# A change to a kernel

A Trainium2 kernel in raw Bass. Each change is traced through the code before it is run; then its result is given, and at the end why.

## The inputs

From the reference program:

~~~python
kernel_name = 'mk_gnn_ffn_d1_gnn_r8_9b7e7c'
~~~

The reference program's inputs, by name, type and shape:

~~~text
x: float32 [1250, 768]
src: int32 [21250]
dst: int32 [21250]
L0_gnn_W1: float32 [1024, 768]
L0_gnn_att_src1: float32 [8, 128]
L0_gnn_att_dst1: float32 [8, 128]
L0_gnn_b1: float32 [1024]
L0_gnn_W2: float32 [768, 1024]
L0_gnn_att_src2: float32 [1, 768]
L0_gnn_att_dst2: float32 [1, 768]
L0_gnn_b2: float32 [768]
L0_ffn_fc1_w: float32 [384, 768]
L0_ffn_fc1_b: float32 [384]
L0_ffn_fc2_w: float32 [768, 384]
L0_ffn_fc2_b: float32 [768]
L0_ffn_gate_pair: float32 [6, 2, 768]
L0_ffn_atom_in_w: float32 [5, 384, 768]
L0_ffn_atom_in_b: float32 [5, 384]
L0_ffn_atom_out_w: float32 [5, 768, 384]
L0_ffn_atom_out_b: float32 [5, 768]
L0_ffn_balance_bias: float32 [6, 2]
~~~

## The kernel

This version passes the check below. Parts that the changes do not touch are left out, as marked.

~~~python
from contextlib import ExitStack
import concourse.bass as bass
from concourse import mybir
F32 = mybir.dt.float32
F32R = mybir.dt.float32r
F16 = mybir.dt.float16
I32 = mybir.dt.int32
ACT = mybir.ActivationFunctionType
ALU = mybir.AluOpType
RMAX = bass.bass_isa.ReduceOp.max
N, D = 1250, 768
H, C = 8, 128
HC = H * C
FH = 384
NE = 21250
NP = 125
NT = N // NP
NG = NT // 2
GW = 2 * NP
# ... lines 20 to 22 left out
SUB = 5
NW = NT * SUB
WD = N // NW
# ... lines 26 to 29 left out
KD, KC, KF = D // 128, HC // 128, FH // 128
HALF = D // 2
NCLS, NATOM = 6, 5
TOK = 32
QW = D // 4
UNIT0, PIECE = 256, 128
UNITS = [range(0, 8), range(8, NATOM * KF)]
SLOPE = 0.2
EPS = 1e-16
LN_EPS = 1e-5
# ... lines 40 to 45 stand in the diff
TBANK = [0, 1, 6, 7, 0]
TFREE = [0, -3, -2, -1, 1]
ATOM_SRC = [(0, 3), (0, 4), (1, 3), (1, 4), (2, 3), (2, 4)]
# ... lines 49 to 51 left out
    engine.nop(nofuse=True)
def freed(engine, semaphore, value):
    if not (isinstance(value, int) and value <= 0):
        engine.wait_ge(semaphore, value)
# ... lines 56 to 60 left out
def gnn_ffn_kernel(nc, x, src_cols, dst_cols, dst_rows, W1, W1T, as1T, ad1T, b1c, W2, W2T, as2T, ad2T,
                   b2, fc1T, fc1b, fc2T, fc2b, gate_pair, atom_inT, atom_inb, atom_outT, atom_outb,
                   balance, out):
    h1_d = nc.dram_tensor("h1_scratch", (N, HC), F32).ap()
    row_d = nc.dram_tensor("src_logit_rows", (H, 2, N), F32).ap()
    lc_d = nc.dram_tensor("log_count_scratch", (N, N), F32).ap()
    ctx = ExitStack()
    with ctx:
        def sb(name, shape, dt=F32, where=ctx):
            return where.enter_context(nc.sbuf_tensor(name, shape, dt))
        def sem(name):
            return ctx.enter_context(nc.semaphore(name))
        ident = sb("ident", [128, 128])
        zeros16 = sb("zeros16", [NP, 128], F16)
        att1 = sb("att1", [C, 2, H])
        att2 = sb("att2", [128, 2, KD])
        attz = sb("attz", [C, H, 2 * H])
        watt1 = sb("watt1", [128, KD, 2 * H])
        watt2 = sb("watt2", [128, KC, 2])
        nad1 = sb("nad1", [NP, H, NT])
        nad2 = sb("nad2", [NP, NT])
        b1_sb = sb("b1_sb", [C, H])
        fc1b_sb = sb("fc1b_sb", [128, KF])
# ... lines 84 to 89 stand in the diff
        w_ctx.close()
        w_ctx = ExitStack()
        w2n_sb = sb("w2n_sb", [128, KD, HC], F32, w_ctx)
        w_ctx.close()
        w_ctx = ExitStack()
        atom_w = [sb(f"atom_w{i}", [128, KD * FH], F32, w_ctx) for i in range(2)]
# ... lines 96 to 111 left out
        pad0 = sb("pad0", [NP, 6 * N], F32, early)
# ... lines 113 to 140 left out
        LC = sb("LC", [NP, NT, N])
        p1 = ExitStack()
        iota2 = sb("iota2", [CE, SUB * NP, 2], F16, p1)
        gcol = sb("gcol", [CE, COLS], F32, p1)
        r16 = sb("r16", [CE, COLS], F16, p1)
        g16 = [sb(f"g16_{p}", [CE, COLS], F16, p1) for p in range(2)]
        hotk = [sb(f"hotk{w}", [CE, TRIP, NP, 2], F16, p1) for w in range(SUB)]
        hotr = [sb(f"hotr{w}", [CE, TRIP, GW, 2], F16, p1) for w in range(SUB)]
        LCw = [sb(f"LCw{p}", [NP, SUB * GW], F32, p1) for p in range(2)]
        stats = [sb(f"stats{p}", [NP, 2, 6], F32, p1) for p in range(2)]
        mv = [sb(f"mv{p}", [NP, 2], F32, p1) for p in range(2)]
        var = [sb(f"var{p}", [NP, 1], F32, p1) for p in range(2)]
        rstd = [sb(f"rstd{p}", [NP, 1], F32, p1) for p in range(2)]
# ... lines 154 to 164 stand in the diff
        whole.close()
        xT_lo = [sb(f"xT_lo{p}", [128, KD, NP], F32R, p1) for p in range(2)]
        xT_lo_first = sb("xT_lo_first", [128, KD, NP], F32R, p1)
        h1st = [sb(f"h1st{p}", [NP, HC], F32, p1) for p in range(2)]
        rows1 = sb("rows1", [H, 2, N], F32, p1)
        tile_rows = [sb(f"tile_rows{p}", [2 * H, NP], F32, p1) for p in range(2)]
        p1.close()
        p3 = ExitStack()
        asb = [sb("asb0", [128, 2, N], F32, p3), None]
        L = [sb(f"L{r}", [NP, N], F32, p3) for r in range(4)]
        asb[1] = sb("asb1", [128, 2, N], F32, p3)
# ... lines 176 to 184 left out
        wrow2 = sb("wrow2", [2, HC], F32, p3)
        PT = [sb(f"PT{s}", [NP, NT, GW], F32, p3) for s in range(2)]
        hT = sb("hT", [C, H, N], F32, p3)
# ... lines 188 to 193 left out
        fc1_sb = sb("fc1_sb", [128, KD, FH], F32, p4)
# ... lines 195 to 203 left out
        L5 = [sb(f"L5_{j}", [NP, N], F32, p4) for j in range(2)]
        LCt = [sb(f"LCt{j}", [NP, N], F32, p4) for j in range(2)]
        asb2 = sb("asb2", [NP, 2, N], F32, p4)
# ... lines 207 to 218 left out
        tokT = sb("tokT", [128, KD, TOK], F32, p4)
# ... lines 220 to 233 left out
        yT = sb("yT", [128, KD, 2, NP], F32, p4)
        gT = sb("gT", [128, KF, GW], F32, p4)
        atom_w.append(sb("atom_w2", [128, KD * FH], F32, p4))
# ... lines 237 to 240 left out
        bank = [ctx.enter_context(nc.psum_tensor(f"bank{b}", [128, 512], F32)) for b in range(8)]
# ... lines 242 to 246 left out
        wattp, watt_done = sem("wattp"), sem("watt_done")
        x_in = [sem(f"x_in{p}") for p in range(2)]
        stat_step, rstd_ready, xn_ready, xt_full, xT_ready = (
            sem(n) for n in ("stat_step", "rstd_ready", "xn_ready", "xt_full", "xT_ready"))
        logit_full, logit_rows, column_full, logit_done, h1_full, h1_out = (
# ... lines 252 to 257 stand in the diff
        hot_ready = [sem(f"hot_ready{w}") for w in range(SUB)]
        hot_used = [sem(f"hot_used{w}") for w in range(SUB)]
# ... lines 260 to 263 left out
        as1c_out, row1_full, row1_out = sem("as1c_out"), sem("row1_full"), sem("row1_out")
# ... lines 265 to 293 left out
        w1_hi_done, w1_lo_done, xT_lo_done = sem("w1_hi_done"), sem("w1_lo_done"), sem("xT_lo_done")
# ... lines 295 to 297 left out
        def _(sp):
# ... lines 299 to 304 left out
            def store_lc(t):
                sp.wait_ge(lc_done, t + 1)
                flat = lc_d.rearrange("n m -> (n m)")[t * NP * N:(t + 1) * NP * N]
# ... lines 308 to 338 left out
            def load_logits(q, h):
                row = row_d[ds(h, 1), :, :].rearrange("a b n -> a (b n)")
                sp.dma_start(asb[q][:, :, :].rearrange("p b n -> p (b n)"), row.to_broadcast([128, 2 * N])
# ... lines 342 to 348 stand in the diff
            for p in range(2):
                sp.wait_ge(h1_stored[p], TWO * (NG - 1))
            sp.wait_ge(xn_ready, NT)
            for a, b in ROWS:
                sp.dma_start(h1s[0][a:b, 0:8, :], h1_d[0:FIRST, 0:C].rearrange("(s p) c -> p s c", p=NP)[a:b, :, :]
# ... lines 354 to 358 left out
            for a, b in ROWS:
                sp.dma_start(h1s[0][a:b, 8:NT, :], h1_d[FIRST:N, 0:C].rearrange("(s p) c -> p s c", p=NP)[a:b, :, :]
                             ).then_inc(head_in[0], 16)
            load_lc(9)
            sp.wait_ge(rows_stored, 32)
# ... lines 364 to 367 left out
            for k in range(KD):
# ... lines 369 to 397 left out
            def load_atom(s):
# ... lines 399 to 401 left out
                sp.dma_start(atom_w[s % 3][:, :].rearrange("p (k n) -> p k n", k=KD if s < NATOM else KF),
# ... lines 403 to 407 left out
            sp.dma_start(b2_sb[:, :], b2.to_broadcast([128, D])).then_inc(bias_in, 16)
            sp.dma_start(fc2b_sb[:, :], fc2b.to_broadcast([128, D])).then_inc(bias_in, 16)
# ... lines 410 to 415 left out
            for r, rows in enumerate(([r for _, r in ATOM_SRC], [l for l, _ in ATOM_SRC])):
                for n in range(0, NCLS):
                    sp.dma_start(bo[n:n + 1, r, :], atom_outb[rows[n]:rows[n] + 1, :]).then_inc(cls_in, 16)
# ... lines 419 to 438 left out
        def _(pool):
            pool.memset(ident[:, :], 0.0).then_inc(consts_made, 1)
            pool.wait_ge(consts_made, 1)
            pool.affine_select(out=ident[:, :], in_=ident[:, :], compare_op=ALU.not_equal, fill=1.0,
# ... lines 443 to 458 left out
            def scale_of(t):
# ... lines 460 to 463 left out
                freed(pool, xn_ready, t - 1)
                pool.tensor_tensor(rstd[p][:, :], var[p][:, :], powers[:, 0:1], ALU.pow).then_inc(rstd_ready, 1)
                pool.wait_ge(rstd_ready, t + 1)
                pool.tensor_scalar(nmr[p][:, :], mv[p][:, 0:1], rstd[p][:, 0:1], -1.0, ALU.mult, ALU.mult
                                   ).then_inc(nmr_ready, 1)
# ... lines 469 to 479 stand in the diff
                    pool.dma_start(x5[j][a:b, :], x[t * NP + a:t * NP + b, :]).then_inc(x5_in[j], 16)
            def add_biases(i):
# ... lines 482 to 506 left out
        def _(act):
            for a, b in ROWS:
# ... lines 509 to 515 stand in the diff
                p = t % 2
                act.wait_ge(nmr_ready, t + 1)
                freed(act, xt_full, t - 1)
                act.activation(xn[p][:, :], xin[p][:, :], ACT.Identity, bias=nmr[p][:, 0:1],
                               scale=rstd[p][:, 0:1]).then_inc(xn_ready, 1)
            def rows_turned(t):
                p = t % 2
                act.wait_ge(xt_full, t + 1)
                freed(act, h1_full, t - 1)
                act.copy(xT[p][:, 0:4, :], bank[3][:, 0:4 * NP].rearrange("p (k n) -> p k n", k=4))
                act.copy(xT[p][:, 4:6, :], bank[4][:, 0:2 * NP].rearrange("p (k n) -> p k n", k=2))
                act.copy(xT_hi[p][:, 0:4, :], bank[3][:, 0:4 * NP].rearrange("p (k n) -> p k n", k=4))
                act.copy(xT_hi[p][:, 4:6, :], bank[4][:, 0:2 * NP].rearrange("p (k n) -> p k n", k=2)
                         ).then_inc(xT_ready, 1)
            def log_counts(t):
                act.wait_ge(cnt_full, t + 1)
                freed(act, lc_stored[t % 2], TWO * (t // 2))
                for b in range(3):
                    c0, c1 = b * 2 * GW, min((b + 1) * 2 * GW, SUB * GW)
                    last = act.activation(LCw[t % 2][:, c0:c1], bank[b][0:NP, 0:c1 - c0], ACT.Ln,
                                          bias=tiny[:, 0:1], scale=2.0)
                last.then_inc(ln_done, 1)
# ... lines 538 to 545 stand in the diff
                for a, b in ROWS:
                    act.dma_start(h1_d[t * NP + a:t * NP + b, :], h1st[t % 2][a:b, :]).then_inc(h1_stored[t % 2], 16)
            act.wait_ge(consts_made, 4)
# ... lines 549 to 552 left out
                    act.dma_start(xin[t % 2][a:b, :], x[t * NP + a:t * NP + b, :]).then_inc(x_in[t % 2], 16)
            normalise(0)
            rows_turned(0)
# ... lines 556 to 569 stand in the diff
                    if i + 3 < NT:
                        load_x(i + 3)
                if i + 1 < NT:
                    log_counts(i + 1)
# ... lines 574 to 588 left out
            def evac(hh, k, first=False, last=False):
# ... lines 590 to 593 left out
                for b in range(5):
# ... lines 595 to 597 left out
                    act.copy(PT[(k - lag) % 2][:, 2 * b:2 * b + 2, :],
                             bank[TBANK[b]][0:NP, 0:2 * GW].rearrange("p (s n) -> p s n", s=2)
                             ).then_inc(tb_evac, 1)
            def rdb_copy(hh, k, first=False, last=False):
# ... lines 602 to 608 left out
                elif k == lag:
                    for p in range(2):
                        act.wait_ge(h1_stored[p], TWO * NG)
                    act.wait_ge(rows_stored, 32)
                i = (k - lag) % 2
                act.copy(rdb[i][:, :], bank[4 + i][:, 0:GW]).then_inc(rdb_ready, 1)
# ... lines 615 to 635 left out
                step(0, k, first=True)
            with act.Fori(1, H // 2) as hh:
                for k in range(2 * NG):
# ... lines 639 to 645 stand in the diff
                act.copy(w2_hi[:, k, :], w2_sb[:, k, :]).then_inc(w2_hi_done, 1)
            for k in range(2 * NG + 1, 2 * NG + 4):
                step(H // 2 - 1, k, last=True)
# ... lines 649 to 653 left out
            def tile_of_hT(p, i):
                freed(act, h2_full, 2 * i + (p - 1))
                act.copy(h1Tt_hi[p][:, :, :], hT[:, :, ds((2 * i + p) * NP, NP)]).then_inc(tile_ready, 1)
            def h2_out(p, i):
                act.wait_ge(h2_full, 2 * i + (p + 1))
                act.copy(h2[:, ds(2 * i + p, 1), 0:HALF].rearrange("p t n -> p (t n)"),
# ... lines 660 to 672 left out
            def evac_5(i, first=False):
                for b in range(5):
# ... lines 675 to 677 left out
                    act.copy(PT5[:, 2 * b:2 * b + 2, :],
                             bank[b % 2][0:NP, 0:2 * GW].rearrange("p (s n) -> p s n", s=2)).then_inc(t5_evac, 1)
            def ffn_5(i, tokens=False):
                for c in range(3):
                    act.wait_ge(y_full, 3 * i + c + 1)
                    act.copy(yT[:, 2 * c:2 * c + 2, :, :], bank[(c + 1) % 2][:, 0:2 * GW]
                             .rearrange("p (k j n) -> p k j n", k=2, j=2)).then_inc(y_evac, 1)
                if tokens:
                    act.wait_ge(y_evac, 3)
                    act.copy(tokT[:, :, :], yT[:, :, 0, 0:TOK]).then_inc(tokT_done, 1)
# ... lines 688 to 692 left out
            def units_out(part):
                for c in range(0, len(UNITS[part]), 4):
                    rows, at0 = TOK * min(4, len(UNITS[part]) - c), c // 4 * PIECE
                    last = act.copy(pre[0:rows, at0:at0 + PIECE], bank[7][0:rows, UNIT0 + at0:UNIT0 + at0 + PIECE])
                last.then_inc(pre_done, 1)
            def hidden_of_atoms(part):
                act.wait_ge(units_turned, part + 1)
                for c, u in enumerate(UNITS[part]):
                    at0 = HALF + TOK * (c % 4)
                    g = act.activation(hid[:, u, :], bank[6 + c // 4][:, at0:at0 + NCLS], ACT.Gelu,
# ... lines 703 to 729 left out
        def _(pe):
            def spans_turned():
                pe.wait_ge(consts_made, 2)
                pe.wait_ge(span_step, 5)
                pe.transpose(bank[2][0:2 * NW, 0:NS], vv[:, :], ident[0:NS, 0:NS]).then_inc(span_turned, 1)
                pe.wait_ge(span_step, 6)
                pe.transpose(bank[2][0:1, 128:128 + 2 * NW], vm[:, :], ident[0:2 * NW, 0:2 * NW]
                             ).then_inc(span_turned, 1)
            def count_edges(t):
# ... lines 739 to 741 left out
                freed(pe, ln_done, t)
# ... lines 743 to 759 left out
                                   start=False, stop=True, skip_group_check=True)
                mm.then_inc(cnt_full, 1)
# ... lines 762 to 806 stand in the diff
                        logit_products(NT - 1)
# ... lines 808 to 824 stand in the diff
                for c in range(4):
                    mm = pe.matmul(bank[5][32 * c:32 * c + 2 * H, 0:QW], attz[:, h, :], w1n_sb[:, h, c * QW:(c + 1) * QW],
# ... lines 827 to 829 left out
            pe.wait_ge(watt_done, 1)
            for k in range(KD):
# ... lines 832 to 845 stand in the diff
                products(i)
                if i + 2 < NT:
                    count_edges(i + 2)
            def turn_bank(hh, k, b, first=False, last=False):
# ... lines 850 to 855 left out
                if first and k == lag and b == 2:
                    pe.wait_ge(h1_out, NT)
                if not (first and k == lag and b < 4):
                    pe.wait_ge(tb_evac, NG * n + TFREE[b])
                for s in range(2):
                    for j in range(2):
                        mm = pe.transpose(bank[TBANK[b]][0:NP, (2 * s + j) * NP:(2 * s + j + 1) * NP],
                                          L[(2 * (k - lag) + j) % 4][:, (2 * b + s) * NP:(2 * b + s + 1) * NP],
                                          ident[0:NP, 0:NP])
# ... lines 865 to 883 left out
            def spread(hh, k, first=False, last=False):
# ... lines 885 to 891 left out
                for j in range(2):
                    t = 2 * g + j
                    mm = pe.transpose(bank[4 + (k - lag) % 2][:, j * NP:(j + 1) * NP],
                                      rden[q][:, t:t + 1].to_broadcast([NP, C]), ident[0:NP, 0:NP])
# ... lines 896 to 905 left out
            for k in range(2 * NG):
                if k == 6:
                    pe.wait_ge(w2n_in, 16 * KD)
                    pe.wait_ge(att_in, 16 * 2)
                    pe.wait_ge(rdb_ready, k - 2)
                    for m in range(KD):
                        for c in range(4):
                            mm = pe.matmul(bank[5][32 * c:32 * c + 2, 0:256], att2[:, :, m], w2n_sb[:, m, c * 256:(c + 1) * 256],
# ... lines 914 to 920 stand in the diff
                        mm = pe.transpose(bank[5][:, 2 * c:2 * (c + 1)], wrow2[:, c * 128:(c + 1) * 128],
# ... lines 922 to 928 stand in the diff
                    step(hh, k)
            for k in range(2 * NG, 2 * NG + 2):
# ... lines 931 to 934 left out
            def second_features(p, i):
                pe.wait_ge(tile_ready, 2 * i + (p + 1))
                freed(pe, h2a_done, 2 * i + (p - 1))
                freed(pe, h2b_done, 2 * i + (p - 1))
                for part, (rows, weights, split) in enumerate(((h1Tt_hi, w2_hi, w2_hi_done), (h1Tt_hi, w2_lo, w2_lo_done),
                                                               (h1Tt_lo, w2_hi, None))):
                    if part == 2:
                        pe.wait_ge(tile_lo_done, 2 * i + (p + 1))
                    for k in range(KC):
                        if part < 2 and p == 0 and isinstance(i, int) and i == 0:
                            pe.wait_ge(split, k + 1)
                        for b, (c0, w) in enumerate(((0, HALF), (HALF, HALF + 2))):
                            mm = pe.matmul(bank[2 * p + b][0:NP, 0:w], rows[p][:, k, :], weights[:, k, c0:c0 + w],
                                           start=(part == 0 and k == 0), stop=(part == 2 and k == KC - 1))
                mm.then_inc(h2_full, 1)
            def spread_logits(p, i):
                pe.wait_ge(h2b_done, 2 * i + (p + 1))
                freed(pe, row_out, 2 * i + (p - 1))
                pe.transpose(bank[4 + p][0:NP, 0:NP], as2c[p][:, 0:1].to_broadcast([NP, NP]), ident[0:NP, 0:NP]
# ... lines 954 to 966 left out
            for k in range(KC):
                mm = pe.matmul(bank[6][0:NP, 0:GW], watt2[:, k, 0:1].to_broadcast([128, NP]), hT[:, k, N - GW:N],
# ... lines 969 to 975 left out
            def turn_5(i):
                pe.wait_ge(exp5, i + 1)
                for b in range(5):
# ... lines 979 to 984 left out
                    for s in range(2):
                        for j in range(2):
                            mm = pe.transpose(bank[b % 2][0:NP, (2 * s + j) * NP:(2 * s + j + 1) * NP],
                                              L5[j][:, (2 * b + s) * NP:(2 * b + s + 1) * NP], ident[0:NP, 0:NP])
                    mm.then_inc(t5_full, 1)
            def turn_units(part):
                pe.wait_ge(pre_done, part + 1)
                for c in range(0, len(UNITS[part]), 4):
                    rows, at0 = TOK * min(4, len(UNITS[part]) - c), c // 4 * PIECE
                    mm = pe.transpose(bank[6 + c // 4][:, HALF:HALF + rows], pre[0:rows, at0:at0 + PIECE],
                                      ident[0:rows, 0:rows])
                mm.then_inc(units_turned, 1)
            def aggregate_5(i, j):
                if j == 0:
                    pe.wait_ge(t5_evac, 5 * i + 5)
                freed(pe, x2_done[j], i)
# ... lines 1001 to 1007 left out
            def turn_y(i):
                pe.wait_ge(y_ready, 2 * i + 2)
                for c in range(3):
# ... lines 1011 to 1015 left out
                    for kk in range(2):
                        for j in range(2):
                            k = 2 * c + kk
                            mm = pe.transpose(bank[(c + 1) % 2][:, (2 * kk + j) * NP:(2 * kk + j + 1) * NP],
                                              y5[j][:, k * 128:(k + 1) * 128], ident[0:NP, 0:NP])
                    mm.then_inc(y_full, 1)
            def atom_units(part):
                pe.wait_ge(tokT_done, 1)
                units = UNITS[part]
                for c in range(0, len(units), 4):
# ... lines 1026 to 1028 left out
                    for k in range(KD):
                        for q, u in enumerate(four):
                            a, m = u // KF, u % KF
                            w = atom_w[a % 3][:, :].rearrange("p (k n) -> p k n", k=KD)
                            at0 = UNIT0 + c // 4 * PIECE
                            mm = pe.matmul(bank[7][TOK * q:TOK * (q + 1), at0:at0 + PIECE], tokT[:, k, :],
                                           w[:, k, m * PIECE:(m + 1) * PIECE], start=(k == 0), stop=(k == KD - 1))
                mm.then_inc(atom_used, (2, NATOM - 2)[part])
            def ffn_up(i, part=None):
                pe.wait_ge(y_evac, 3 * i + 3)
                freed(pe, out_done[1], i)
                if part is not None:
                    atom_units(part)
                for m in range(KF):
                    for k in range(KD):
                        mm = pe.matmul(bank[6 + m // 2][:, (m % 2) * GW:(m % 2 + 1) * GW],
                                       fc1_sb[:, k, m * 128:(m + 1) * 128],
                                       yT[:, k, :, :].rearrange("p j n -> p (j n)"),
                                       start=(k == 0), stop=(k == KD - 1))
# ... lines 1048 to 1079 left out
            for i in range(1, NG):
# ... lines 1081 to 1086 left out
                ffn_up(i - 1, part={1: 0, 2: 1}.get(i))
# ... lines 1088 to 1099 left out
        def _(dve):
            def statistics(t):
# ... lines 1102 to 1107 left out
                freed(dve, nmr_ready, t - 1)
# ... lines 1109 to 1121 left out
            dve.scalar_tensor_tensor(a3[:, :], tlo[:, :], cmax[:, 0:1], a2[:, :], ALU.is_le, ALU.mult
                                     ).then_inc(span_step, 1)
            dve.wait_ge(span_step, 4)
            dve.tensor_scalar(vv[:, 0:NW], a3[:, :], cidx[:, 0:1], None, ALU.mult)
            dve.tensor_scalar(vv[:, NW:2 * NW], a3[:, :], cidx[:, 1:2], None, ALU.mult).then_inc(span_step, 1)
# ... lines 1127 to 1129 left out
            dve.tensor_scalar(qa[:, :], srcf[:, :], 1.0 / GW, 0.5 / GW - 0.5, ALU.mult, ALU.add).then_inc(edge_step, 1)
# ... lines 1131 to 1141 left out
            dve.scalar_tensor_tensor(r16[:, 0:NCH], qc[:, :], -float(GW), srcf[:, :], ALU.mult, ALU.add
                                     ).then_inc(edge_step, 1)
            dve.scalar_tensor_tensor(gcol[:, 0:NCH], dstf[:, :], float(SUB), qc[:, :], ALU.mult, ALU.add
# ... lines 1145 to 1149 left out
            wide = lambda v: v[:, :].unsqueeze(2).to_broadcast([1, NT, SUB])
# ... lines 1151 to 1155 left out
            then(dve.tensor_scalar(flat(nf), first, 1.0, -1.0, ALU.max, ALU.mult))
            then(dve.tensor_reduce(st[:, :], nf[:, :, :], mybir.AxisListType.X, ALU.min))
            then(dve.tensor_tensor(off[0][:, :, :], nf[:, :, :], wide(st), ALU.subtract))
            then(dve.tensor_scalar(flat(off[1]), flat(off[0]), 7.0, None, ALU.min))
            then(dve.tensor_tensor(sw[:, :, :], off[1][:, :, :], wide(st), ALU.add))
            then(dve.tensor_tensor(flat(need[0]), last, flat(sw), ALU.subtract))
            then(dve.tensor_scalar(flat(need[1]), flat(need[0]), 1.0 / TRIP, (1.0 - NS) / TRIP, ALU.mult, ALU.add))
# ... lines 1163 to 1167 left out
            then(dve.scalar_tensor_tensor(packed[:, NT:2 * NT], run[4][:, 8:18], 32.0, run[0][:, 9:19],
                                          ALU.mult, ALU.add))
            dve.wait_ge(consts_made, 12)
            then(dve.tensor_tensor(offw[:, :, :], off[1][:, :, :],
                                   eights[:, :].unsqueeze(1).to_broadcast([1, NT, SUB]), ALU.mult))
            then(dve.tensor_reduce(offs[:, :], offw[:, :, :], mybir.AxisListType.X, ALU.add))
            then(dve.scalar_tensor_tensor(packed[:, 0:NT], st[:, :], 2.0 ** 15, offs[:, :], ALU.mult, ALU.add))
# ... lines 1175 to 1182 left out
            def one_hots(t, starts, trips):
# ... lines 1184 to 1187 left out
                with dve.Fori(0, count) as c:
                    for w in range(SUB):
# ... lines 1190 to 1192 left out
                        dve.tensor_tensor(hotr[w][:, :, :, :],
                                          iota2[:, 0:GW, :].unsqueeze(1).to_broadcast([CE, TRIP, GW, 2]),
                                          r16[:, ds(2 * pair, 2 * TRIP)].rearrange("p (q j) -> p q j", j=2)
                                          .unsqueeze(2).to_broadcast([CE, TRIP, GW, 2]), ALU.is_equal)
                        dve.tensor_tensor(hotk[w][:, :, :, :],
                                          iota2[:, w * NP:(w + 1) * NP, :].unsqueeze(1).to_broadcast([CE, TRIP, NP, 2]),
                                          g16[t % 2][:, ds(2 * pair, 2 * TRIP)].rearrange("p (q j) -> p q j", j=2)
                                          .unsqueeze(2).to_broadcast([CE, TRIP, NP, 2]), ALU.is_equal
                                          ).then_inc(hot_ready[w], 1)
                if t + 1 < NT:
                    local_rows(t + 1)
                    return plan_of(t + 1)
            def mend(t):
# ... lines 1206 to 1215 stand in the diff
                                  ).then_inc(logit_rows, 1)
            def rows_lower(t):
                p = t % 2
                dve.wait_ge(xT_ready, t + 1)
                low = xT_lo[p] if t else xT_lo_first
# ... lines 1221 to 1238 stand in the diff
                    r = dve.tensor_copy(wrow2[:, c * 256:(c + 1) * 256], bank[5][32 * c:32 * c + 2, 0:256])
                r.then_inc(watt_done, 1)
            def watt2_out():
                dve.wait_ge(wattp, 4)
                both = bank[5][:, 0:2 * KC].rearrange("p (k c) -> p k c", k=KC)
                dve.tensor_copy(watt2[:, :, :], both).then_inc(watt_done, 1)
                dve.tensor_copy(w2_sb[:, :, D:D + 2], both).then_inc(watt_done, 1)
            statistics(1)
            dve.wait_ge(edge_step, 6)
            local_rows(0)
            dve.wait_ge(plan_ready, 1)
            dve.wait_ge(consts_made, 14)
# ... lines 1251 to 1258 stand in the diff
            spread = attz[:, :, :].rearrange("c h m -> c (h m)")
            for side in range(2):
                at0 = side * H
                dve.tensor_copy(spread[:, at0:at0 + (2 * H + 1) * (H - 1) + 1:2 * H + 1], att1[:, side, :]
# ... lines 1263 to 1265 left out
            dve.wait_ge(wattp, 1)
            for c in range(4):
                r = dve.tensor_copy(wrow1[:, c * QW:(c + 1) * QW], bank[5][32 * c:32 * c + 2 * H, 0:QW])
# ... lines 1269 to 1283 stand in the diff
                    mend(i + 1)
            dve.wait_ge(cnt_full, NT)
# ... lines 1286 to 1292 stand in the diff
                if last:
                    return
                q, g, n, h = at(hh, k, 0)
                if g == 0:
# ... lines 1297 to 1300 left out
                    dve.tensor_copy(nadh[q][:, :], nad1[:, ds(h, 1), :].rearrange("p h t -> p (h t)")
                                    ).then_inc(nadh_done, 1)
                    dve.wait_ge(nadh_done, h + 1)
                for j in range(2):
# ... lines 1305 to 1309 left out
                    dve.scalar_tensor_tensor(L[r][:, :], asb[q][0:NP, 1, :], nadh[q][:, t:t + 1], asb[q][0:NP, 0, :],
# ... lines 1311 to 1321 left out
                dve.tensor_scalar(nm[q][:, 2 * g:2 * g + 2], mx[q][:, 2 * g:2 * g + 2], FLOOR, -1.0,
                                  ALU.max, ALU.mult).then_inc(nm_ready, 1)
# ... lines 1324 to 1333 left out
            def multiply(hh, k, first=False, last=False):
# ... lines 1335 to 1343 left out
                dve.tensor_tensor(tmp[i][:, :], bank[2 + i][:, 0:GW], rdb[i][:, :], ALU.mult).then_inc(mul_done, 1)
# ... lines 1345 to 1357 left out
            def w2_lower(ks):
                for k in ks:
                    dve.wait_ge(w2_hi_done, k + 1)
                    dve.tensor_tensor(w2_lo[:, k, :], w2_sb[:, k, :], w2_hi[:, k, :].bitcast(F32), ALU.subtract
# ... lines 1362 to 1369 left out
            def h2_out(p, i):
# ... lines 1371 to 1374 left out
                dve.tensor_scalar(nad2[:, ds(t, 1)], last[0:NP, HALF + 1:HALF + 2], SLOPE - 1.0, None, ALU.mult)
                dve.tensor_copy(h2[:, ds(t, 1), HALF:D].rearrange("p t n -> p (t n)"), last[0:NP, 0:HALF]
                                ).then_inc(h2b_done, 1)
            def row_of(source, t, start, width):
                dve.wait_ge(row_full, t + 1)
                dve.tensor_copy(asb2[:, 0, ds(start, width)], source[0:NP, 0:width])
                dve.tensor_scalar(asb2[:, 1, ds(start, width)], source[0:NP, 0:width], SLOPE, None, ALU.mult
# ... lines 1382 to 1384 left out
            def tile_lower(p, i):
                dve.wait_ge(tile_ready, 2 * i + (p + 1))
                dve.tensor_tensor(h1Tt_lo[p][:, :, :], hT[:, :, ds((2 * i + p) * NP, NP)],
                                  h1Tt_hi[p][:, :, :].bitcast(F32), ALU.subtract).then_inc(tile_lo_done, 1)
# ... lines 1389 to 1403 left out
            row_of(bank[6], NT - 2, N - GW, GW)
# ... lines 1405 to 1409 left out
            def logits_5(i, first=False):
# ... lines 1411 to 1424 left out
                dve.tensor_scalar(nm5[:, :], mx5[:, :], FLOOR, -1.0, ALU.max, ALU.mult).then_inc(nm5_ready, 1)
            def norm_5(i, j, first=False):
# ... lines 1427 to 1432 left out
                for b in range(2):
                    c = slice(b * HALF, (b + 1) * HALF)
                    s = dve.scalar_tensor_tensor(x2[j][:, c], bank[2 + 2 * j + b][0:NP, 0:HALF], rden5[:, j:j + 1],
                                                 x5[j][:, c], ALU.mult, ALU.add)
# ... lines 1437 to 1449 left out
                dve.tensor_scalar(y5[j][:, :], x2[j][:, :], mv5[j][:, 0:1], rstd5[j][:, 0:1],
                                  ALU.subtract, ALU.mult).then_inc(y_ready, 1)
# ... lines 1452 to 1590 left out
~~~

## The check

Each version is built for the chip and then run in the instruction-level simulator with its race detector on. The run must end, and the outputs must be finite and agree with the reference within bounds. A version can fail by a data race, a semaphore race, a deadlock, NaN or inf, wrong values, a read of memory that it has not written, or a refusal by the build. The simulator fills memory that was never written with NaN and refuses most reads of bytes that still belong to an earlier tile. The race detector takes semaphore waits and drains, with what follows from them, as order. Queue order serves between TensorE's matmuls and transposes, except in the row-tile case below; on another engine it does not order a compute instruction's write after an earlier compute instruction's read, whatever the distance. It also counts as data races, when nothing orders them, two engines on one PSUM bank and 32-partition quadrant, reads included; two matmuls from different row tiles of one tiling mode into one bank and quadrant; and two Pool instructions in which different Q7 cores both read or both write the same 16 partitions, the cores being counted from each operand's start partition. A wait on an engine's compute instruction covers its earlier compute instructions. Most reads of SBUF or PSUM bytes last written under another tensor's name are refused, padding included.

## Change 1, to the kernel above

~~~diff
--- before.py
+++ after.py
@@ -40,6 +40,14 @@
 NORM_EPS = 1e-12
 FLOOR = -1e29
 FIRST = 8 * NP
+FUSED = NT - 2
+ROWT = FUSED - 1
+ROWN = ROWT * NP
+WH = HC + 2 * H
+THIRDS = ((6, 0, 352), (7, 352, 704), (5, 704, WH))
+HALVES = ((6, 0, 512), (7, 512, HC))
+LOGIT0 = HC - 704
+TURNED = 256
 CUT = 112
 ROWS = ((0, CUT), (CUT, NP))
 TWO = 16 * len(ROWS)
@@ -84,6 +92,7 @@
         tiny = sb("tiny", [NP, 1])
         powers = sb("powers", [NP, 4])
         as1c = sb("as1c", [NP, 2])
+        asc = [sb(f"asc{p}", [NP, H]) for p in range(2)]
         plan = sb("plan", [1, 2 * NT], I32)
         w_ctx = ExitStack()
         w1n_sb = sb("w1n_sb", [C, H, D], F32, w_ctx)
@@ -154,11 +163,11 @@
         nmr = [sb(f"nmr{p}", [NP, 1], F32, p1) for p in range(2)]
         xin = [sb(f"xin{p}", [NP, D], F32, p1) for p in range(2)]
         xn = [sb(f"xn{p}", [NP, D], F32, p1) for p in range(2)]
-        w1_hi = sb("w1_hi", [128, KD, HC], F32R, p1)
+        w1_hi = sb("w1_hi", [128, KD, WH], F32R, p1)
         whole = ExitStack()
-        w1_sb = sb("w1_sb", [128, KD, HC], F32, whole)
+        w1_sb = sb("w1_sb", [128, KD, WH], F32, whole)
         whole.close()
-        w1_lo = sb("w1_lo", [128, KD, HC], F32R, p1)
+        w1_lo = sb("w1_lo", [128, KD, WH], F32R, p1)
         xT_hi = [sb(f"xT_hi{p}", [128, KD, NP], F32R, p1) for p in range(2)]
         whole = ExitStack()
         xT = [sb(f"xT{p}", [128, KD, NP], F32, whole) for p in range(2)]
@@ -252,6 +261,7 @@
             sem(n) for n in ("logit_full", "logit_rows", "column_full", "logit_done", "h1_full", "h1_out"))
         h1_stored = [sem(f"h1_stored{p}") for p in range(2)]
         rows_stored = sem("rows_stored")
+        col_done, rows_full, rows_out = sem("col_done"), sem("rows_full"), sem("rows_out")
         span_step, span_turned, edge_step, plan_ready = (
             sem(n) for n in ("span_step", "span_turned", "edge_step", "plan_ready"))
         plan_step, g16_set = sem("plan_step"), sem("g16_set")
@@ -342,7 +352,7 @@
                              ).then_inc(asb_in[q], 16)
             sp.wait_ge(rows_stored, 16)
             sp.wait_ge(cnt_full, NT)
-            sp.dma_start(asb[0][:, :, 0:FIRST], row_d[0:1, :, 0:FIRST].to_broadcast([128, 2, FIRST])
+            sp.dma_start(asb[0][:, :, 0:ROWN], row_d[0:1, :, 0:ROWN].to_broadcast([128, 2, ROWN])
                          ).then_inc(asb_first, 16)
             store_lc(8)
             load_lc(7)
@@ -469,11 +479,12 @@
             pool.wait_ge(powers_set, 2)
             for t in range(NT):
                 scale_of(t)
-            pool.wait_ge(logit_rows, FIRST // NP)
-            pool.dma_start(row_d[:, :, 0:FIRST], rows1[:, :, 0:FIRST]).then_inc(rows_stored, 16)
-            pool.wait_ge(logit_rows, NT)
+            pool.wait_ge(rows_out, ROWT)
+            pool.dma_start(row_d[:, :, 0:ROWN], rows1[:, :, 0:ROWN]).then_inc(rows_stored, 16)
+            pool.wait_ge(rows_out, FUSED)
+            pool.wait_ge(logit_rows, NT - FUSED)
             pool.wait_ge(rows_stored, 16)
-            pool.dma_start(row_d[:, :, FIRST:N], rows1[:, :, FIRST:N]).then_inc(rows_stored, 16)
+            pool.dma_start(row_d[:, :, ROWN:N], rows1[:, :, ROWN:N]).then_inc(rows_stored, 16)
             def load_x5(i, j):
                 t = 2 * i + j
                 for a, b in ROWS:
@@ -509,7 +520,7 @@
                 act.dma_start(srci[a:b, :], src_cols[a:b, :]).then_inc(edges_in, 16)
             act.wait_ge(edges_in, 3 * TWO)
             for k in range(0, KD, 3):
-                act.dma_start(w1_sb[:, k:k + 3, :], W1T.rearrange("(k p) n -> p k n", p=128)[:, k:k + 3, :]
+                act.dma_start(w1_sb[:, k:k + 3, 0:HC], W1T.rearrange("(k p) n -> p k n", p=128)[:, k:k + 3, :]
                               ).then_inc(w1_in[k // 3], 16)
             act.dma_start(w1n_sb[:, :, :], W1.rearrange("(h c) d -> c h d", c=C)).then_inc(w1n_in, 16)
             def normalise(t):
@@ -538,8 +549,9 @@
             def features_out(t):
                 act.wait_ge(h1_full, t + 1)
                 freed(act, h1_stored[t % 2], TWO * (t // 2))
-                for half in range(2):
-                    c = act.copy(h1st[t % 2][:, half * 512:(half + 1) * 512], bank[6 + half][0:NP, :])
+                for b, c0, c1 in (THIRDS if t < FUSED else HALVES):
+                    c1 = min(c1, HC)
+                    c = act.copy(h1st[t % 2][:, c0:c1], bank[b][0:NP, 0:c1 - c0])
                 c.then_inc(h1_out, 1)
             def store_h1(t):
                 act.wait_ge(h1_out, t + 1)
@@ -556,14 +568,14 @@
             for k in range(KD):
                 if k % 3 == 0:
                     act.wait_ge(w1_in[k // 3], 16)
-                act.copy(w1_hi[:, k, :], w1_sb[:, k, :]).then_inc(w1_hi_done, 1)
+                act.copy(w1_hi[:, k, 0:HC], w1_sb[:, k, 0:HC]).then_inc(w1_hi_done, 1)
             normalise(1)
             rows_turned(1)
             log_counts(0)
             normalise(2)
+            log_counts(1)
             features_out(0)
             load_x(4)
-            log_counts(1)
             for i in range(1, NT):
                 if i > 1:
                     features_out(i - 1)
@@ -639,7 +651,7 @@
                     step(hh, k)
             step(H // 2 - 1, 2 * NG, last=True)
             act.wait_ge(w2_in, 16)
-            act.wait_ge(watt_done, 5)
+            act.wait_ge(watt_done, 6)
             act.wait_ge(tb_full, NG * NG * H)
             act.wait_ge(stt_done, NT * H)
             for k in range(KC):
@@ -762,45 +774,60 @@
             def turn(t):
                 pe.wait_ge(xn_ready, t + 1)
                 freed(pe, xT_ready, t)
+                freed(pe, rows_out, t - 2)
                 for k in range(KD):
                     b, c = (3, k) if k < 4 else (4, k - 4)
                     mm = pe.transpose(bank[b][:, c * NP:(c + 1) * NP], xn[t % 2][:, k * 128:(k + 1) * 128],
                                       ident[0:NP, 0:NP])
                 mm.then_inc(xt_full, 1)
             def logit_products(t):
+                j = t - FUSED
                 pe.wait_ge(xT_ready, t + 1)
-                freed(pe, logit_done, t)
+                if j == 0:
+                    pe.wait_ge(h1_out, FUSED)
+                    pe.wait_ge(col_done, FUSED)
+                freed(pe, logit_done, j)
                 for k in range(KD):
                     mm = pe.matmul(bank[5][0:2 * H, 0:NP], watt1[:, k, :], xT[t % 2][:, k, :],
                                    start=(k == 0), stop=(k == KD - 1))
                 mm.then_inc(logit_full, 1)
             def logit_columns(t):
-                pe.wait_ge(logit_rows, t + 1)
+                pe.wait_ge(logit_rows, t - FUSED + 1)
                 alone(pe)
                 pe.transpose(bank[5][0:NP, 128:128 + 2 * H], tile_rows[t % 2][:, :], ident[0:2 * H, 0:2 * H]
                              ).then_inc(column_full, 1)
+            def logit_turn(t):
+                pe.wait_ge(col_done, t + 1)
+                pe.wait_ge(xT_ready, t + 3)
+                pe.transpose(bank[4][0:H, TURNED:TURNED + NP], asc[t % 2][:, :], ident[0:NP, 0:NP]
+                             ).then_inc(rows_full, 1)
             def spread_last(j):
                 pe.wait_ge(as1c_out, j + 1)
                 pe.wait_ge(xT_ready, NT)
+                if j == 0:
+                    pe.wait_ge(col_done, FUSED)
+                    pe.transpose(bank[3][0:NP, NP:2 * NP], asc[ROWT % 2][:, 0:1].to_broadcast([NP, NP]), ident[0:NP, 0:NP])
+                else:
+                    pe.wait_ge(rows_out, FUSED)
                 pe.transpose(bank[3 + j][0:NP, 0:NP], as1c[:, j:j + 1].to_broadcast([NP, NP]), ident[0:NP, 0:NP]
                              ).then_inc(row1_full, 1)
-            def products(t, parts=(0, 1, 2)):
+            def products(t, parts=(0, 1, 2), pieces=None):
                 freed(pe, h1_out, t)
+                freed(pe, col_done, t)
                 low = xT_lo if t else [xT_lo_first]
                 for part, (rows, weights) in enumerate(((xT_hi, w1_hi), (xT_hi, w1_lo), (low, w1_hi))):
                     if part not in parts:
                         continue
                     if part == 2:
                         pe.wait_ge(xT_lo_done, t + 1)
-                    for half in range(2):
+                    for b, c0, c1 in pieces or (THIRDS if t < FUSED else HALVES):
                         for k in range(KD):
-                            if t == 0 and half == 0 and part < 2:
+                            if t == 0 and b == 6 and part < 2:
                                 pe.wait_ge((w1_hi_done, w1_lo_done)[part], k + 1)
-                            mm = pe.matmul(bank[6 + half][0:NP, :], rows[t % 2][:, k, :],
-                                           weights[:, k, half * 512:(half + 1) * 512],
+                            mm = pe.matmul(bank[b][0:NP, 0:c1 - c0], rows[t % 2][:, k, :], weights[:, k, c0:c1],
                                            start=(part == 0 and k == 0), stop=(part == 2 and k == KD - 1))
-                    if 0 < t < NT - 2 and part == 1:
-                        logit_columns(t)
+                    if 0 < t <= FUSED and part == 1:
+                        logit_turn(t - 1)
                     if t == NT - 2 and part == 0:
                         logit_columns(t)
                     if t == NT - 2 and part == 1:
@@ -808,17 +835,17 @@
                         spread_last(0)
                     if t == NT - 1 and part == 0:
                         spread_last(1)
-                if parts[-1] == 2:
+                if t > 0 or pieces == THIRDS[2:]:
                     mm.then_inc(h1_full, 1)
             spans_turned()
             turn(0)
             pe.wait_ge(xT_ready, 1)
-            products(0, parts=(0,))
+            products(0, parts=(0,), pieces=THIRDS[:2])
             pe.wait_ge(consts_made, 14)
             pe.wait_ge(plan_ready, 1)
             count_edges(0)
             turn(1)
-            products(0, parts=(1, 2))
+            products(0, parts=(1, 2), pieces=THIRDS[:2])
             pe.wait_ge(w1n_in, 16)
             pe.wait_ge(attz_set, 3)
             for h in range(H):
@@ -832,14 +859,13 @@
                 mm = pe.transpose(bank[5][:, 256 + 2 * H * k:256 + 2 * H * (k + 1)], wrow1[:, k * 128:(k + 1) * 128],
                                   ident[0:2 * H, 0:2 * H])
             mm.then_inc(wattp, 1)
-            pe.wait_ge(watt_done, 2)
-            logit_products(0)
+            pe.wait_ge(watt_done, 3)
+            products(0, pieces=THIRDS[2:])
             count_edges(2)
-            logit_columns(0)
             for i in range(1, NT):
-                if i < NT - 1:
+                if i == NT - 2:
                     logit_products(i)
-                else:
+                if i == NT - 1:
                     logit_columns(i)
                 if i < NT - 1:
                     turn(i + 1)
@@ -914,7 +940,7 @@
                                            start=(m == 0), stop=(m == KD - 1))
                     mm.then_inc(wattp, 1)
                 if k == 7:
-                    pe.wait_ge(watt_done, 3)
+                    pe.wait_ge(watt_done, 4)
                 if k == 8:
                     pe.wait_ge(rdb_ready, k - 2)
                     for c in range(KC):
@@ -922,7 +948,7 @@
                                           ident[0:2, 0:2])
                     mm.then_inc(wattp, 1)
                 if k == 9:
-                    pe.wait_ge(watt_done, 5)
+                    pe.wait_ge(watt_done, 6)
                 step(0, k, first=True)
             with pe.Fori(1, H // 2) as hh:
                 for k in range(2 * NG):
@@ -1206,10 +1232,20 @@
                 dve.wait_ge(ln_done, t + 1)
                 v = LCw[t % 2][:, :]
                 dve.scalar_tensor_tensor(v, v, 1e30, v, ALU.mult, ALU.min).then_inc(lc_done, 1)
+            def column_out(t):
+                dve.wait_ge(h1_full, t + 1)
+                freed(dve, rows_full, t - 1)
+                dve.tensor_copy(asc[t % 2][:, :], bank[5][0:NP, LOGIT0:LOGIT0 + H])
+                dve.tensor_scalar(nad1[:, :, t], bank[5][0:NP, LOGIT0 + H:LOGIT0 + 2 * H], SLOPE - 1.0, None, ALU.mult
+                                  ).then_inc(col_done, 1)
+            def rows_of(t):
+                dve.wait_ge(rows_full, t + 1)
+                turned = bank[4][0:H, TURNED:TURNED + NP]
+                dve.tensor_copy(rows1[:, 0, t * NP:(t + 1) * NP], turned)
+                dve.tensor_scalar(rows1[:, 1, t * NP:(t + 1) * NP], turned, SLOPE, None, ALU.mult).then_inc(rows_out, 1)
             def logits_out(t):
                 p = t % 2
-                dve.wait_ge(logit_full, t + 1)
-                freed(dve, column_full, t - 1)
+                dve.wait_ge(logit_full, t - FUSED + 1)
                 dve.tensor_copy(tile_rows[p][:, :], bank[5][0:2 * H, 0:NP])
                 dve.tensor_copy(rows1[:, 0, t * NP:(t + 1) * NP], bank[5][0:H, 0:NP])
                 dve.tensor_scalar(rows1[:, 1, t * NP:(t + 1) * NP], bank[5][0:H, 0:NP], SLOPE, None, ALU.mult
@@ -1221,18 +1257,19 @@
                 dve.tensor_tensor(low[:, :, :], xT[p][:, :, :], xT_hi[p][:, :, :].bitcast(F32), ALU.subtract
                                   ).then_inc(xT_lo_done, 1)
             def logit_columns_out(t):
-                dve.wait_ge(column_full, t + 1)
-                if t >= NT - 2:
-                    j = t - (NT - 2)
-                    dve.tensor_copy(as1c[:, j:j + 1], bank[5][0:NP, 128:129]).then_inc(as1c_out, 1)
+                j = t - FUSED
+                dve.wait_ge(column_full, j + 1)
+                dve.tensor_copy(as1c[:, j:j + 1], bank[5][0:NP, 128:129]).then_inc(as1c_out, 1)
                 dve.tensor_scalar(nad1[:, :, t], bank[5][0:NP, 128 + H:128 + 2 * H], SLOPE - 1.0, None, ALU.mult
                                   ).then_inc(logit_done, 1)
             def row_last(j):
                 dve.wait_ge(row1_full, j + 1)
-                at0 = FIRST + j * NP
-                dve.tensor_copy(asb[0][0:NP, 0, at0:at0 + NP], bank[3 + j][0:NP, 0:NP])
-                dve.tensor_scalar(asb[0][0:NP, 1, at0:at0 + NP], bank[3 + j][0:NP, 0:NP], SLOPE, None, ALU.mult
-                                  ).then_inc(row1_out, 1)
+                spread_tiles = ((ROWT, NP), (FUSED, 0)) if j == 0 else ((NT - 1, 0),)
+                for t, c0 in spread_tiles:
+                    dve.tensor_copy(asb[0][0:NP, 0, t * NP:(t + 1) * NP], bank[3 + j][0:NP, c0:c0 + NP])
+                    r = dve.tensor_scalar(asb[0][0:NP, 1, t * NP:(t + 1) * NP], bank[3 + j][0:NP, c0:c0 + NP], SLOPE, None,
+                                          ALU.mult)
+                r.then_inc(row1_out, 1)
             def wrow2_out():
                 dve.wait_ge(wattp, 3)
                 for c in range(4):
@@ -1251,8 +1288,8 @@
             ahead = one_hots(0, *plan_of(0))
             for k in range(KD):
                 dve.wait_ge(w1_hi_done, k + 1)
-                dve.tensor_tensor(w1_lo[:, k, :], w1_sb[:, k, :], w1_hi[:, k, :].bitcast(F32), ALU.subtract
-                                  ).then_inc(w1_lo_done, 1)
+                dve.tensor_tensor(w1_lo[:, k, 0:HC], w1_sb[:, k, 0:HC], w1_hi[:, k, 0:HC].bitcast(F32),
+                                  ALU.subtract).then_inc(w1_lo_done, 1)
             rows_lower(0)
             dve.wait_ge(attz_set, 1)
             dve.wait_ge(att1_in, 16 * 2)
@@ -1269,15 +1306,25 @@
             r.then_inc(watt_done, 1)
             mend(0)
             dve.wait_ge(wattp, 2)
-            dve.tensor_copy(watt1[:, :, :], bank[5][:, 256:256 + 2 * H * KD].rearrange("p (k c) -> p k c", k=KD)
-                            ).then_inc(watt_done, 1)
+            turned = bank[5][:, 256:256 + 2 * H * KD].rearrange("p (k c) -> p k c", k=KD)
+            dve.tensor_copy(watt1[:, :, :], turned)
+            dve.tensor_copy(w1_hi[:, :, HC:WH], turned).then_inc(watt_done, 1)
+            dve.wait_ge(watt_done, 2)
+            dve.tensor_tensor(w1_lo[:, :, HC:WH], turned, w1_hi[:, :, HC:WH].bitcast(F32), ALU.subtract
+                              ).then_inc(watt_done, 1)
             for i in range(NT):
-                logits_out(i)
+                if 0 < i <= FUSED:
+                    column_out(i - 1)
+                if i >= FUSED:
+                    logits_out(i)
                 if i > 0:
                     rows_lower(i)
                 if i + 2 < NT:
                     ahead = one_hots(i + 2, *ahead)
-                logit_columns_out(i)
+                if i >= FUSED:
+                    logit_columns_out(i)
+                if 0 < i <= FUSED:
+                    rows_of(i - 1)
                 if i + 3 < NT:
                     statistics(i + 3)
                 if i + 1 < NT:
@@ -1286,7 +1333,7 @@
             for j in range(2):
                 row_last(j)
             dve.wait_ge(row1_out, 2)
-            dve.wait_ge(logit_done, NT)
+            dve.wait_ge(logit_done, NT - FUSED)
             dve.wait_ge(cnt_full, NT)
             dve.wait_ge(xt_full, NT)
             def logits(hh, k, first=False, last=False):
~~~

### Trace

1. Hunks in the diff's order.
- Constants: NT=10, so FUSED=8, ROWT=7, ROWN=875, WH=1024+16=1040. THIRDS is bank 6 columns 0:352, bank 7 352:704, bank 5 704:1040. HALVES is banks 6 and 7. LOGIT0=320, TURNED=256.
- SBUF: `asc` (two of 32 B) is added; w1_hi, w1_sb and w1_lo widen from HC to WH.
- Semaphores: col_done, rows_full and rows_out are added.
- SP: the first asb load now covers 0:ROWN.
- Pool: row stores follow rows_out and logit_rows.
- ACT: slices of w1 to 0:HC, features_out by pieces, log_counts(1) moved ahead of features_out(0), watt_done 5 to 6.
- PE: turn, logit_products, logit_columns, logit_turn, spread_last, products, the prologue and the loop, then watt_done 3/5 to 4/6.
- DVE: column_out, rows_of, logits_out, logit_columns_out, row_last, w1_lo slices, the watt1 block, the loop, the final logit_done wait.

2. Shapes. Bank 5's piece is 336 fp32 wide, below 512; the logits lie at 320:336. Source logits are 320:328 and destination logits 328:336, matching `LOGIT0 + H:LOGIT0 + 2 * H`. In bank 4, turn uses 0:250 and logit_turn 256:381. Everything fits its 2 KiB bank.

3. Are columns HC:WH of w1_hi and w1_lo written, under those names, before PE reads them? `dve.tensor_copy(w1_hi[:, :, HC:WH], turned).then_inc(watt_done, 1)` makes 2; DVE waits for 2, and the subtraction into w1_lo makes 3. PE has `pe.wait_ge(watt_done, 3)` before `products(0, pieces=THIRDS[2:])`. w1_sb shares its layout with w1_lo, and its HC:WH part is never read. That wait also covers DVE's reads of bank 5 columns 256:352, which the product then overwrites. Closed.

4. watt_done elsewhere: wrow1 1, w1_hi 2, w1_lo 3, wrow2 4, watt2_out 5 and 6. PE waits for 4 at k==7 and for 6 at k==9; ACT waits for 6. These agree.

5. Prologue of tile 0. The two calls with THIRDS[:2] give no h1_full, because t is 0 and pieces differ; the third call gives one. features_out(0) then sees all three banks complete. Does ACT's moved log_counts(1) block? It needs cnt_full 2. The call count_edges(1) is in left-out lines, so its exact position cannot be fixed, but count_edges(2) follows the third piece and needs ln_done 2, which the moved call supplies without waiting for features_out(0).

6. Bank 4 sharing, middle trip i=4. PE issues turn(5), which waits for rows_out 3, so rows_of(2) has read. ACT empties bank 4 in rows_turned(5), giving xT_ready 6. logit_turn(3) waits for `xT_ready, t + 3` = 6 and col_done 4, then writes. rows_of(3) reads after rows_full 4, and turn(6) waits for rows_out 4. ACT's and DVE's reads of bank 4 are therefore never concurrent. The PSUM page of the Trainium skill counts two reading engines on one bank and quadrant as a collision too, and these waits exclude it.

7. asc reuse: column_out(4) writes asc[0] after rows_full 3, meaning logit_turn(2), its last reader, is complete. Closed by `freed(dve, rows_full, t - 1)`.

8. Could one_hots stall the chain? On trip 4 DVE does column_out(3) and rows_lower(4) before one_hots(6). PE's products(4) needs col_done 4 and xT_lo_done 5, both already given. count_edges(6) then consumes the hots, after which rows_of(3) runs. No cycle in this trip.

9. Bank 5 at the switch, i=8. logit_products(8) waits for h1_out 8 and col_done 8. features_out(7) and column_out(7) supply them, both after h1_full 8. logits_out(8) waits for logit_full 1 (t-FUSED+1), and logit_columns(8) for logit_rows 1. Inside products(8), logit_turn(7) waits for xT_ready 10, which turn(9), issued just before, permits. spread_last(0) waits for xT_ready 10 and col_done 8. These counts can be met.

10. Last trip, i=9. The call `products(i)` follows the turn block, unconditional inside `for i in range(1, NT)`; its branch `if t == NT - 1 and part == 0` also expects t=9. Its entry holds `freed(pe, h1_out, t)`, needing 9, given by features_out(8). Next is `freed(pe, col_done, t)`, needing col_done 9.

11. Who increments col_done? Only `column_out`, once per call, on its second instruction. The DVE calls are `if 0 < i <= FUSED: column_out(i - 1)`, so i=1..8 and t=0..7: eight increments. The semaphore is new in this diff, so unchanged lines cannot raise it. Tile 8 goes through logits_out and logit_columns_out, which give logit_rows and logit_done instead.

12. Does `freed` soften this? It skips only when `isinstance(value, int) and value <= 0`; with 9 it issues `engine.wait_ge(semaphore, value)`. At t=8 the wait is for 8 and passes; at t=9 it is for 9 and col_done stays at 8. PE stops before the first matmul of products(9).

13. Consequences: spread_last(1) never runs, so row1_full stays at 1 and DVE sticks in row_last(1); h1_full stays at 9, so ACT's features_out(9) cannot be done either. No engine waiting downstream can raise col_done.

14. Remaining places. Pool: rows_out 7 comes from rows_of(6) and rows_out 8 from rows_of(7); logit_rows reaches 2 only if both fused-out tiles run logits_out, and logits_out(9) depends on logit_products(9), issued within products(8). Row stores can be met. row_last(0) reads bank 3 columns 125:250 for tile 7 and 0:125 for tile 8, matching spread_last(0). Space grows by 384+384+64 B at most; the total cannot be formed from the printed lines.

15. Weighing. The new bank hand-offs are covered by waits, and no race or unwritten read turned up in the printed lines. The wait for col_done 9 against eight increments fails on every schedule. The forecast is a deadlock with PE held at the start of products(9).

Verdict before the run: it deadlocks (chance of passing: 3 in 100).

### Result

The version failed with a data race.

~~~text
PsumBankConflict: PSUM bank conflict (core 0): DVE READ(bank5) and the earlier Activation READ(bank5) both use PSUM bank 5, partitions 0-31, and nothing orders them: the earlier instruction is Activation instruction #32 and engine DVE is only synchronized with Activation instructions through #29.
Prior Instruction I-546 : ACT TensorCopy out=[dt.float32@h1st0_set+704:[[1024, 125], [1, 320]]] in=[dt.float32@bank5_set:[[512, 125], [1, 320]]]  update:S[h1_out]++1
Current Instruction I-5829 : DVE TensorCopy wait:S[h1_full]>=1 out=[dt.float32@asc0_set:[[8, 125], [1, 8]]] in=[dt.float32@bank5_set+320:[[512, 125], [1, 8]]] 
~~~

## Trying a fix

The message pairs ACT's read of bank 5, columns 0:320 into `h1st0` (I-546, giving `h1_out`), with DVE's read at 320 into `asc0` (I-5829, waiting only for `h1_full` 1). The change put tile 0's last features and its logits in bank 5, so `features_out(0)` and `column_out(0)` are released by one count and may read together. The line at fault is `dve.wait_ge(h1_full, t + 1)`, a producer wait alone. Every fused tile needs one reader behind the other. `h1_out` rises on ACT's bank 5 copy, the last of `THIRDS`, so DVE can wait for t + 1 of it without making ACT wait for DVE. Steps 10 to 12 hold separately: `products(9)` asks `col_done` for 9 where eight come; its wait needs a cap at `FUSED`.

~~~diff
--- before.py
+++ after.py
@@ -814,5 +814,5 @@
             def products(t, parts=(0, 1, 2), pieces=None):
                 freed(pe, h1_out, t)
-                freed(pe, col_done, t)
+                freed(pe, col_done, min(t, FUSED))
                 low = xT_lo if t else [xT_lo_first]
                 for part, (rows, weights) in enumerate(((xT_hi, w1_hi), (xT_hi, w1_lo), (low, w1_hi))):
@@ -1235,4 +1235,5 @@
             def column_out(t):
                 dve.wait_ge(h1_full, t + 1)
+                dve.wait_ge(h1_out, t + 1)
                 freed(dve, rows_full, t - 1)
                 dve.tensor_copy(asc[t % 2][:, :], bank[5][0:NP, LOGIT0:LOGIT0 + H])
~~~

ACT's bank 5 copy now precedes DVE's reads for tiles 0 to 7, and the next product into bank 5 still waits for both. In the printed lines ACT reaches `features_out(t)` on work that DVE issues before `column_out(t)`, so no cycle appears. Tile 9 uses banks 6 and 7 only, so `col_done` 8 suffices. The risk left is ACT's loop body in left-out lines, and a further fault hidden by the early stop. Chance of passing: 83 in 100.

The patched version passed the check.

The pass confirms that the two hunks together suffice; no run tested the `FUSED` cap alone, and the patched version was not run on a chip. The new wait cures the conflict. It gives up the overlap of `column_out` with ACT's copies from banks 6 and 7; a `col_done` wait before ACT's bank 5 copy would keep it by the printed lines, but that form was not run and part of ACT's loop is left out. "Tile 9 uses banks 6 and 7 only" is false: `logit_products` writes `bank[5][0:2 * H, 0:NP]` for tile 9 too, after the wait for `col_done` at `FUSED` that it makes for tile 8.

## Why change 1 failed

The rule that decides is on the Trainium skill's PSUM page: two engines on one bank and 32-partition quadrant collide, reads against reads and disjoint columns included. Before the change ACT read features from banks 6 and 7, while DVE alone read the logits in bank 5.

Results on a chip can be wrong too: ScalarE and VectorE reads overlapping in this way raised `PSUM_COLLISION` and mostly returned wrong data.

The trace in hindsight. Step 9 had the racing pair in view: features_out(7) and column_out(7) "supply them, both after h1_full 8". It took the shared wait as satisfaction of a count and did not ask whether the two readers are ordered against each other. Step 6 applied the read-against-read rule to bank 4 only, so step 15's claim that the bank hand-offs are covered is false. `for b, c0, c1 in (THIRDS if t < FUSED else HALVES)` in `features_out`, set beside `bank[5][0:NP, LOGIT0:LOGIT0 + H]` in `column_out`, shows the pair already at tile 0.

Step 3 also overstates one range: the product writes bank 5 columns 0:336, so of the columns 256:352 that DVE reads it overwrites only 256:336. The wait covers all of them either way.

The col_done arithmetic of steps 10 to 12 holds. The patched version caps that wait with `min(t, FUSED)`. The hang was not run, since the conflict at tile 0 stops the check first. The trace's error was ranking a fault of tile 9 first without having found the one at tile 0.

To carry over. When a change packs a second result into a PSUM bank that another engine already evacuates, list every access to that bank, reads and writes, and check that any two by different engines on the same 32-partition quadrant are ordered against each other. A common wait on the producing matmul does not order two readers, and disjoint columns do not excuse them.
